# A change to a kernel

A Trainium2 kernel in raw Bass. Each change is traced through the code before it is run; then its result is given, and at the end why.

## The inputs

From the reference program:

~~~python
kernel_name = 'mk_vit_tower_d1_tok_img4096_r4_0de3b4'
~~~

The reference program's inputs, by name, type and shape:

~~~text
x: float32 [64, 128, 64, 2]
L0_tok_log_dt: float32 [128]
L0_tok_B: float32 [128, 64, 2]
L0_tok_inv_A_real: float32 [128, 64]
L0_tok_A_imag: float32 [128, 64]
L0_attn_wq: float32 [1024, 1024]
L0_attn_wk: float32 [256, 1024]
L0_attn_wv: float32 [256, 1024]
L0_attn_wo: float32 [1024, 1024]
L0_ffn_W_base: float32 [1024, 1024]
L0_ffn_b_base: float32 [1024]
L0_ffn_lora_A: float32 [16, 8, 1024]
L0_ffn_lora_B: float32 [16, 1024, 8]
L0_ffn_router_W: float32 [16, 1024]
L0_ffn_router_b: float32 [16]
L0_ffn_domain_prior: float32 [16]
L0_ffn_active: int32 [4]
~~~

## The kernel

This version passes the check below. Parts that the changes do not touch are left out, as marked.

~~~python
import math
from contextlib import ExitStack
import concourse.bass as bass
import numpy as np
from concourse import mybir
P = 128
ALU = mybir.AluOpType
ACT = mybir.ActivationFunctionType
AX_X = mybir.AxisListType.X
F32 = mybir.dt.float32
F16 = mybir.dt.float16
I32 = mybir.dt.int32
CB, T, NS, D = 64, 128, 64, 1024
L0 = 256
L1 = D // L0
CH = 8
NCH = T // CH
HQ, HKV, HD = 32, 8, 32
GR = HQ // HKV
KC = D // P
NQKV = (HQ + 2 * HKV) * HD
NQ, NO = NQKV // P, D // P
NE, NA, R = 16, 4, 8
AR = NA * R + NA
ROUND = 12582912.0
TURN = 6.2831850
XS = 512.0
LSHIFT = 2.0 ** -20
EPS = 1e-5
NEG = -3e38
SCALING = 2.0
C_ID, C_Q, C_L0, C_MASK, C_COS, C_SIN, C_E = 0, 128, 129, 385, 513, 545, 577
C_DR = C_E + 1
C_OWN = C_DR + R
C_ONE = C_OWN + 1
C_ALL = C_ONE + 1
# ... lines 37 to 52 left out
def token_kernel(nc, sem, x, log_dt, b_re_im, inv_a, a_imag, const, ident, w, tok_h):
    with ExitStack() as ctx:
        def sb(name, shape, dt=F32):
            return ctx.enter_context(nc.sbuf_tensor(name, shape, dt))
        def pb(name, shape, dt=F32):
            return ctx.enter_context(nc.psum_tensor(name, shape, dt))
# ... lines 59 to 70 left out
        wmag = sb("wmag", [P, L1 - 1, NS])
        wre = sb("wre", [P, L1 - 1, NS])
        wim = sb("wim", [P, L1 - 1, NS])
        tmp = sb("tmp", [P, 18, NS])
        gre = sb("gre", [P, L1, NS])
        gim = sb("gim", [P, L1, NS])
        mix = sb("mix", [P, 6, L1 - 1, NS])
        NT = 2 * L1 + 2
        tab_h = sb("tab_h", [P, NT, P])
        tab_c = tab_h[:, :, :].rearrange("p t (n a) -> p a t n", a=2)
        tab = sb("tab", [P, NT, P])
        tabc = sb("tabc", [P, 2, NT, CH])
        xc = sb("xc", [P, 2, CH // 2, NS, 2])
        xs = sb("xs", [P, 2, CH // 2, NS, 2])
        u = sb("u", [P, 2, CH, L0])
        k = sb("k", [P, CH, L0])
        v = sb("v", [P, 2, CH, L0])
        z = sb("z", [P, 2, CH, L1, CB])
        c2 = sb("c2", [P, CH, CB])
        z2 = sb("z2", [P, CH, L1, CB])
        part_max = sb("part_max", [P, NCH])
        kout = ctx.enter_context(nc.sbuf_tensor("kout", [P, 2, 4, 2, L0], F32, side="right"))
        ct1 = pb("ct1", [P, 2, CH, CB])
        ct2 = pb("ct2", [P, 2, CH, CB])
        kps = [pb(f"kps{i}", [P, 2, L0]) for i in range(4)]
# ... lines 96 to 98 left out
        s_kst = w["k_stored"]
        s_at = sem("act_table_step")
        s_dt = sem("dve_table_step")
# ... lines 102 to 105 left out
        s_tabc = sem("chunk_tables")
        s_swap = sem("x_swapped")
        s_ct = sem("c_turned")
        s_u = sem("turns_ready")
        s_k = sem("whole_turns")
        s_f = sem("fraction_ready")
        s_e = sem("decay_ready")
        s_sin = sem("sine_ready")
        s_v = sem("v_ready")
        s_c2 = sem("second_c_copied")
        s_z1 = sem("z_first")
        s_z2 = sem("z_second")
        s_z = sem("z_ready")
        s_kp = sem("k_in_psum")
        s_part = sem("maxima_of_parts")
        s_kev = sem("k_copied")
        x_v = x.rearrange("c (j e) n r -> e c j (n r)", e=2)
        out_v = tok_h.rearrange("c h (q e l) -> e c h q l", e=2, l=L0)
        def chunks(eng, body):
            body(-1, 1)
            body(0, 0)
            body(1, 1)
            with eng.Fori(1, NCH // 2 - 2) as pair:
                body(pair * 2, 0)
                body(pair * 2 + 1, 1)
            for ch in range(NCH - 4, NCH):
                body(ch, ch % 2)
        def exists(ch):
            return not isinstance(ch, int) or 0 <= ch < NCH
        def by_step(c):
            return c.unsqueeze(2).to_broadcast([P, CH, L1, CB])
        def by_column(row, r):
            return tabc[:, r, row:row + L1].rearrange("p m h -> p h m").unsqueeze(3).to_broadcast([P, CH, L1, CB])
        block = ctx.enter_context(nc.Block())
        @block.sync
        def _(sp):
            sp.dma_start(const[:, :], ident).then_inc(s_tabin, 16)
            sp.dma_start(ldt[:, :], log_dt.rearrange("(h a) -> h a", a=1)).then_inc(s_tabin, 16)
            sp.dma_start(iar[:, :], inv_a).then_inc(s_tabin, 16)
            sp.dma_start(aim[:, :], a_imag).then_inc(s_tabin, 16)
            sp.dma_start(bri[:, :, :], b_re_im).then_inc(s_tabin, 16)
            def load_x(ch, r):
                for e in range(2):
                    sp.dma_start(xc[e * CB:(e + 1) * CB, r],
                                 x_v[e, :, bass.ds(ch * (CH // 2), CH // 2), :]).then_inc(s_xin[r], 16)
            load_x(0, 0)
            load_x(1, 1)
            at = 0
            for name in ("wq", "wk", "wv"):
                n = w[name].shape[0] // P
                sp.dma_start(w["raw_a"][:, at:at + n], w[name].rearrange("(i p) k -> p i k", p=P)).then_inc(w["qkv_in"], 16)
                at += n
            def body(ch, r):
                if not exists(ch):
                    return
                if exists(ch + 2):
                    sp.wait_ge(s_ct, ch + 1)
                    load_x(ch + 2, r)
                for g in range(CH // 4):
                    sp.wait_ge(s_kev, ch * CH + g * 4 + 4)
                    for e in range(2):
                        sp.dma_start(out_v[e, :, bass.ds(ch * CH + g * 4, 4)],
                                     kout[e * CB:(e + 1) * CB, g % 2]).then_inc(s_kst[g % 2], 16)
            chunks(sp, body)
        @block.gpsimd
        def _(pool):
            def swap(ch, r):
                pool.wait_ge(s_xin[r], (ch - r) * 16 + 32)
                if exists(ch - 2):
                    pool.wait_ge(s_ct, ch - 1)
                for a in range(2):
                    ins = nc.gpsimd.tensor_tensor(xs[:, r, :, :, a], xc[:, r, :, :, 1 - a],
                                                  const[:, C_ONE:C_ONE + 1].unsqueeze(1).to_broadcast([P, CH // 2, NS]), ALU.mult)
                ins.then_inc(s_swap, 1)
            def body(ch, r):
                if not exists(ch):
                    pool.wait_ge(s_tabin, 80)
                    swap(0, 0)
                    swap(1, 1)
                if not exists(ch + 1):
                    return
                nxt = 1 - r
                pool.wait_ge(s_c2, ch + 2)
                pool.wait_ge(s_tabc, ch + 2)
                if exists(ch):
                    pool.wait_ge(s_z, ch + 1)
                nc.gpsimd.tensor_tensor(z2[:, :], by_step(c2[:, :, :]), by_column(L1, nxt), ALU.mult).then_inc(s_z2, 1)
                pool.wait_ge(s_z2, ch + 2)
                pool.wait_ge(s_z1, ch + 2)
                nc.gpsimd.tensor_tensor(z[:, nxt], z[:, nxt], z2[:, :], ALU.add).then_inc(s_z, 1)
                if exists(ch) and exists(ch + 2):
                    swap(ch + 2, r)
            chunks(pool, body)
            pool.wait_ge(w["s_mx"], 1)
            nc.gpsimd.partition_all_reduce(w["mxa"][:, 0:1], w["mx"][:, 0:1], P,
                                           bass.bass_isa.ReduceOp.max).then_inc(w["s_all"], 1)
        @block.scalar
        def _(act):
            def step(ins):
                ins.then_inc(s_at, 1)
            act.wait_ge(s_tabin, 80)
            step(nc.scalar.activation(dt[:, :], ldt[:, :], ACT.Exp))
            step(nc.scalar.activation(ear[:, :], iar[:, :], ACT.Exp))
            act.wait_ge(s_dt, 1)
            step(nc.scalar.activation(e0[:, :], re[:, :], ACT.Exp))
            step(nc.scalar.activation(th[:, :], re[:, :], ACT.Tanh, scale=0.5))
            for m in range(1, L1):
                step(nc.scalar.activation(wmag[:, m - 1], re[:, :], ACT.Exp, scale=float(m * L0)))
            act.wait_ge(s_dt, 11)
            step(nc.scalar.activation(sines[:, :, :], turns[:, :, :], ACT.Sin, scale=TURN))
            for h in range(HQ):
                at = h // 16 * 512 + h % GR * P + h // GR % 4 * HD
                act.dma_start(w["raw_b"][:, :, at:at + HD],
                             w["wo"].rearrange("(i p) k -> p i k", p=P)[:, :, h * HD:(h + 1) * HD]).then_inc(w["wo_in"], 16)
            act.wait_ge(s_tt, 2)
            half = NT // 2
            for i in range(2):
                nc.scalar.activation(tab[:, i * half:(i + 1) * half, :],
                                     tps[i][:, :, :, :].rearrange("p r a b -> p (r a b)")[:, 0:half * P]
                                     .rearrange("p (a b) -> p a b", b=P), ACT.Copy).then_inc(s_tev, 1)
            def body(ch, r):
                def decay(nxt):
                    act.wait_ge(s_tabc, ch + 2)
                    if exists(ch - 1):
                        act.wait_ge(s_kp, ch * CH)
                    for h in range(CH):
                        ins = nc.scalar.activation(v[:, nxt, h], const[:, C_L0:C_L0 + L0], ACT.Exp,
                                                   scale=tabc[:, nxt, NT - 2, h:h + 1])
                    ins.then_inc(s_e, 1)
                def sine(nxt):
                    act.wait_ge(s_f, ch + 2)
                    nc.scalar.activation(u[:, nxt], u[:, nxt], ACT.Sin, scale=TURN).then_inc(s_sin, 1)
                def copies(h0, h1):
                    for h in range(h0, h1):
                        act.wait_ge(s_kp, ch * CH + h + 1)
                        if h % 4 == 0 and (not isinstance(ch, int) or ch >= 1):
                            act.wait_ge(s_kst[h // 4 % 2], ch * 32)
                        nc.scalar.activation(kout[:, h // 4 % 2, h % 4], kps[h % 4][:, :, :], ACT.Copy).then_inc(s_kev, 1)
                parts = (decay, sine) if r else (sine, decay)
                if exists(ch + 1):
                    act.wait_ge(s_ct, ch + 2)
                    if exists(ch):
                        act.wait_ge(s_z2, ch + 1)
                    nc.scalar.activation(c2[:, :, :], ct2[:, 1 - r], ACT.Copy).then_inc(s_c2, 1)
                    parts[0](1 - r)
                if exists(ch):
                    copies(0, 3)
                if exists(ch + 1):
                    parts[1](1 - r)
                if exists(ch):
                    copies(3, CH)
            chunks(act, body)
        @block.vector
        def _(dve):
            n = [0]
            def step(ins):
                n[0] += 1
                ins.then_inc(s_dt, 1)
                dve.wait_ge(s_dt, n[0])
            V = nc.vector
            TS, TT, STT = V.tensor_scalar, V.tensor_tensor, V.scalar_tensor_tensor
            dve.wait_ge(s_tabin, 80)
            dve.wait_ge(s_at, 2)
            step(TS(re[:, :], ear[:, :], dt[:, 0:1], -1.0, ALU.mult, ALU.mult))
            step(TS(turns[:, 0], aim[:, :], dt[:, 0:1], 1.0 / (2 * math.pi), ALU.mult, ALU.mult))
            step(TS(turns[:, 1], turns[:, 0], 0.5, None, ALU.mult))
            for m in range(1, L1):
                step(TS(turns[:, 2 * m], turns[:, 0], float(m * L0), None, ALU.mult))
                step(TS(turns[:, 2 * m + 1], turns[:, 0], float(m * L0), 0.25, ALU.mult, ALU.add))
            step(TS(tab_c[:, 0, NT - 1], turns[:, 0], 1.0, None, ALU.mult))
            TS(whole[:, :, :], turns[:, :, :], ROUND, -ROUND, ALU.add, ALU.add).then_inc(s_whole, 1)
            dve.wait_ge(s_whole, 1)
            step(TT(turns[:, :, :], turns[:, :, :], whole[:, :, :], ALU.subtract))
# ... lines 279 to 321 left out
            step(V.tensor_copy(tab_c[:, 1, NT - 2], re[:, :]))
            V.tensor_copy(tab_c[:, 1, NT - 1], tab_c[:, 0, NT - 1]).then_inc(s_tabh, 1)
            dve.wait_ge(s_tev, 2)
            def body(ch, r):
                nxt = 1 - r
                if exists(ch + 1):
                    if exists(ch - 1):
                        dve.wait_ge(s_e, ch)
                        dve.wait_ge(s_z2, ch)
                    V.tensor_copy(tabc[:, nxt], tab[:, :, bass.ds((ch + 1) * CH, CH)]).then_inc(s_tabc, 1)
                    dve.wait_ge(s_tabc, ch + 2)
                    for h in range(CH):
                        ins = TS(u[:, nxt, h], const[:, C_L0:C_L0 + L0], tabc[:, nxt, NT - 1, h:h + 1],
                                 const[:, C_Q:C_Q + 1], ALU.mult, ALU.add)
                    ins.then_inc(s_u, 1)
                    dve.wait_ge(s_u, ch + 2)
                    TS(k[:, :], u[:, nxt], ROUND, -ROUND, ALU.add, ALU.add).then_inc(s_k, 1)
                    dve.wait_ge(s_k, ch + 2)
                    TT(u[:, nxt], u[:, nxt], k[:, :], ALU.subtract).then_inc(s_f, 1)
                if exists(ch):
                    dve.wait_ge(s_e, ch + 1)
                    dve.wait_ge(s_sin, ch + 1)
                    TT(v[:, r], v[:, r], u[:, r], ALU.mult).then_inc(s_v, 1)
                if exists(ch + 1):
                    dve.wait_ge(s_ct, ch + 2)
                    if exists(ch - 1):
                        dve.wait_ge(s_kp, ch * CH)
                    TT(z[:, nxt], by_step(ct1[:, nxt]), by_column(0, nxt), ALU.mult).then_inc(s_z1, 1)
                if exists(ch):
                    if not isinstance(ch, int) or ch < 2:
                        dve.wait_ge(w["qkv_in"], 48)
                    n_part = NQ * D // NCH
                    V.tensor_reduce(part_max[:, bass.ds(ch, 1)],
                                    w["raw_a"][:, :, :].rearrange("p i k -> p (i k)")[:, bass.ds(ch * n_part, n_part)],
                                    AX_X, ALU.max, apply_absolute_value=True).then_inc(s_part, 1)
            chunks(dve, body)
            dve.wait_ge(s_part, NCH)
            V.tensor_reduce(w["mx"][:, 0:1], part_max[:, :], AX_X, ALU.max).then_inc(w["s_mx"], 1)
        @block.tensor
        def _(pe):
            idt = const[:, C_ID:C_ID + P]
            pe.wait_ge(s_tabh, 1)
            for i in range(NT):
                half = NT // 2
                ps = tps[i // half][:, :, :, :].rearrange("p r a b -> p (r a b)")
                ins = nc.tensor.transpose(ps[:, i % half * P:(i % half + 1) * P], tab_h[:, i], idt)
                if i % half == half - 1:
                    ins.then_inc(s_tt, 1)
            pe.wait_ge(s_tev, 2)
            def turn_c(ch, r):
                pe.wait_ge(s_swap, ch + 1)
                if exists(ch - 2):
                    pe.wait_ge(s_z1, ch - 1)
                    pe.wait_ge(s_c2, ch - 1)
                for j in range(CH // 2):
                    for src, dst in ((xc, ct1), (xs, ct2)):
                        ins = nc.tensor.transpose(dst[:, r, 2 * j:2 * j + 2].rearrange("p a b -> p (a b)"),
                                                  src[:, r, j], idt)
                ins.then_inc(s_ct, 1)
            def body(ch, r):
                if exists(ch):
                    pe.wait_ge(s_z, ch + 1)
                    pe.wait_ge(s_v, ch + 1)
                    for h in range(CH):
                        if h >= 4 or exists(ch - 1):
                            pe.wait_ge(s_kev, ch * CH + (h - 3))
                        for q in range(2):
                            ins = nc.tensor.matmul(kps[h % 4][:, q], z[:, r, h, 2 * q:2 * q + 2].rearrange("p a b -> p (a b)"),
                                                   v[:, r, h], start=True, stop=True)
                        ins.then_inc(s_kp, 1)
                    if exists(ch + 2):
                        turn_c(ch + 2, r)
                else:
                    turn_c(0, 0)
                    turn_c(1, 1)
            chunks(pe, body)
S_QKV, S_O, S_B, S_AR, S_LB, U_SC, U_O, U_B, U_AR, U_L, P_QKV, P_O, P_B, P_AR, P_LB, N_SCALES = range(16)
def prepare_weights(nc, sem, w, keep):
    with ExitStack() as ctx:
        def sb(name, shape, dt=F32):
            return ctx.enter_context(nc.sbuf_tensor(name, shape, dt))
        def pb(name, shape, dt=F32):
            return ctx.enter_context(nc.psum_tensor(name, shape, dt))
        const, id16, scal, minus_half = keep["const"], keep["id16"], keep["scal"], keep["minus_half"]
        raw_a, raw_b = w["raw_a"], w["raw_b"]
        spare = keep["b_lo"][:, :, :].rearrange("p c n -> p (c n)").bitcast(F32).rearrange("p (i n) -> p i n", i=4)
# ... lines 408 to 418 left out
        ring = [pb(f"wt{i}", [P, 4, P]) for i in range(4)]
# ... lines 420 to 422 left out
        s_in = [w["qkv_in"], w["wo_in"], sem("w_base_loaded"), sem("lora_b_loaded")]
# ... lines 424 to 447 left out
        TENSOR = {"qkv": 0, "o": 1, "b": 2}
        J_HOT, J_AR, J_LB, J_PICK, J_END = 14, 16, 2 * NQ, 2 * NQ + 6, 2 * NQ + 2 * NO
        block = ctx.enter_context(nc.Block())
        @block.sync
        def _(sp):
            for done in w["k_stored"]:
                sp.wait_ge(done, T // 8 * 32)
            sp.dma_start(la[:, :], w["lora_a"].rearrange("e r k -> (e r) k")).then_inc(s_small, 16)
            sp.dma_start(rw[:, :], w["router_w"]).then_inc(s_small, 16)
            sp.dma_start(acti[:, :], w["active"].rearrange("(o a) -> o a", o=1).to_broadcast([P, NA])).then_inc(s_small, 16)
            sp.dma_start(prb[:, 0:1], w["prior"].rearrange("(e o) -> e o", o=1)).then_inc(s_small, 16)
            sp.dma_start(prb[:, 1:2], w["router_b"].rearrange("(e o) -> e o", o=1)).then_inc(s_small, 16)
            sp.dma_start(keep["bias"][:, :], w["b_base"].rearrange("(o n) -> o n", o=1).to_broadcast([P, D])).then_inc(s_small, 16)
            for c in range(KC):
                sp.dma_start(lb[:, c], w["lora_b"][:, c * P:(c + 1) * P, :].rearrange("e o r -> o e r")).then_inc(s_in[3], 16)
            half = NO // 2
            for i in range(2):
                sp.wait_ge(s_wt, 2 * half * (i + 1))
                sp.dma_start(raw_a[:, i * half:(i + 1) * half],
                             w["wb"][i * half * P:(i + 1) * half * P].rearrange("(i p) k -> p i k", p=P)).then_inc(s_in[2], 16)
        @block.gpsimd
        def _(pool):
            nc.gpsimd.memset(minus_half[:, :], -0.5)
            nc.gpsimd.memset(keep["shift"][:, :], LSHIFT).then_inc(s_cst, 1)
            for i in (1, 2):
                pool.wait_ge(s_lmx, i)
                nc.gpsimd.partition_all_reduce(mxa[:, i:i + 1], mx[:, i:i + 1], P, bass.bass_isa.ReduceOp.max).then_inc(s_all, 1)
            pool.wait_ge(s_lmx, 4)
            nc.gpsimd.partition_all_reduce(mxa[:, 3:5], mx[:, 3:5], P, bass.bass_isa.ReduceOp.max).then_inc(s_all, 1)
        @block.scalar
        def _(act):
            nc.scalar.activation(id16[:, :], const[:, C_ID:C_ID + P], ACT.Copy).then_inc(s_cst, 1)
            def high(j):
                raw, i, a, name = jobs[j]
                if i == 0 and a == 0:
                    act.wait_ge(s_scal[TENSOR[name]], 1)
                act.wait_ge(s_wt, j + 1)
                nc.scalar.activation(keep[name + "_hi"][:, 4 * a:4 * a + 4, i * P:(i + 1) * P], ring[j % 4][:, :, :],
                                     ACT.Copy, scale=scal[:, S_QKV + TENSOR[name]:S_QKV + TENSOR[name] + 1]).then_inc(s_whi, 1)
            for j in range(J_LB):
                high(j)
            act.wait_ge(s_lbt, 1)
            nc.scalar.activation(lbt[:, :], ps_b[:, :, :].rearrange("p a b -> p (a b)"), ACT.Copy).then_inc(s_lbt, 1)
            for j in range(J_LB, J_END):
                high(j)
            act.wait_ge(s_pr, 1)
            nc.scalar.activation(prs[:, :], prs[:, :], ACT.Ln).then_inc(s_pr, 1)
            act.wait_ge(s_scal[3], 1)
            act.wait_ge(s_ps, 3)
            nc.scalar.activation(keep["lbs"][:, :], ps_b[:, :, :].rearrange("p a b -> p (a b)"), ACT.Copy,
                                 scale=scal[:, S_LB:S_LB + 1]).then_inc(s_lbt, 1)
            nc.scalar.activation(keep["ar_hi"][:, :, :], ps_ar[:, :, :], ACT.Copy,
                                 scale=scal[:, S_AR:S_AR + 1]).then_inc(s_lbt, 1)
            for j in range(J_END, len(jobs)):
                high(j)
        @block.vector
        def _(dve):
            V = nc.vector
            TS, TT, STT = V.tensor_scalar, V.tensor_tensor, V.scalar_tensor_tensor
            n = [0]
            k = [0]
            def scale_step(ins):
                n[0] += 1
                ins.then_inc(s_sc, 1)
                dve.wait_ge(s_sc, n[0])
            def hot_step(ins):
                k[0] += 1
                ins.then_inc(s_hot, 1)
                dve.wait_ge(s_hot, k[0])
            def absmax(col, src):
                V.tensor_reduce(mx[:, col:col + 1], src, mybir.AxisListType.XY, ALU.max,
                                apply_absolute_value=True).then_inc(s_lmx, 1)
            def powers(c0, c1):
                m, p, s = mxa[:, c0:c1], scal[:, P_QKV + c0:P_QKV + c1], scal[:, c0:c1]
                scale_step(TS(m, m, 2.0 ** -20, None, ALU.max))
                scale_step(TS(p.bitcast(I32), m.bitcast(I32), 0x7F800000, None, ALU.bitwise_and))
                scale_step(TS(s.bitcast(I32), p.bitcast(I32), -1.0, float((127 + 14 + 127) << 23), ALU.mult, ALU.add))
            def col(i):
                return scal[:, i:i + 1]
            def low(j):
                raw, i, a, name = jobs[j]
                dve.wait_ge(s_whi, j + 1)
                cut = (slice(None), slice(4 * a, 4 * a + 4), slice(i * P, (i + 1) * P))
                STT(keep[name + "_lo"][cut], ring[j % 4][:, :, :], col(S_QKV + TENSOR[name]), keep[name + "_hi"][cut],
                    ALU.mult, ALU.subtract).then_inc(s_wlo, 1)
            dve.wait_ge(s_all, 1)
            powers(0, 1)
            scale_step(TT(col(U_SC), col(P_QKV), col(P_QKV), ALU.mult))
            TS(col(U_SC), col(U_SC), -1.0 / math.sqrt(HD) / 64.0, None, ALU.mult).then_inc(s_scal[0], 1)
            for j in range(J_HOT):
                low(j)
# ... lines 539 to 545 left out
            for i in range(2):
                ins = TS(prw[:, i], const[0:NE, C_L0:C_L0 + P], 0.0, prb[:, i:i + 1], ALU.mult, ALU.add)
            ins.then_inc(s_sel, 1)
            dve.wait_ge(s_in[1], 16 * HQ)
            absmax(1, raw_b[:, :, :])
            for j in range(J_HOT, 2 * NQ):
                low(j)
            dve.wait_ge(s_all, 2)
            powers(1, 2)
            STT(col(U_O), col(P_QKV), 2.0 ** -17, col(P_O), ALU.mult, ALU.mult).then_inc(s_scal[1], 1)
            dve.wait_ge(s_ps, 1)
            TS(prs[:, :], ps_p[:, 0], 1e-12, None, ALU.add).then_inc(s_pr, 1)
            for j in range(2 * NQ, J_LB + 2):
                low(j)
            dve.wait_ge(s_in[2], 32)
            absmax(2, raw_a[:, 0:NO, :])
            for j in range(J_LB + 2, J_PICK):
# ... lines 563 to 569 left out
            powers(2, 3)
            TS(col(U_B), col(P_B), 2.0 ** -14 / XS, None, ALU.mult).then_inc(s_scal[2], 1)
            powers(3, 5)
            scale_step(TS(col(U_AR), col(P_AR), 2.0 ** -14 / XS, None, ALU.mult))
            STT(col(U_L), col(P_AR), SCALING * 2.0 ** -17, col(P_LB), ALU.mult, ALU.mult).then_inc(s_scal[3], 1)
            dve.wait_ge(s_pr, 2)
            TT(keep["lp"][:, :], prs[:, :], ps_p[:, 1], ALU.add)
# ... lines 577 to 585 left out
        def _(pe):
            idt = const[:, C_ID:C_ID + P]
            def turn(j):
                raw, i, a, name = jobs[j]
                if i == 0 and a == 0:
                    pe.wait_ge(s_in[TENSOR[name]], {"qkv": 48, "o": 16 * HQ, "b": 32}[name])
                if j >= 4:
                    pe.wait_ge(s_wlo, j - 3)
                for c in range(4):
                    ins = nc.tensor.transpose(ring[j % 4][:, c], raw[:, i, (4 * a + c) * P:(4 * a + c + 1) * P], idt)
                ins.then_inc(s_wt, 1)
            for j in range(J_AR):
                turn(j)
            pe.wait_ge(s_sel, 1)
            for i in range(2):
                ins = nc.tensor.matmul(ps_p[:, i], prw[:, i], hot[:, :], start=True, stop=True)
            ins.then_inc(s_ps, 1)
            for c in range(KC):
                turn(J_AR + c)
                nc.tensor.matmul(ps_ar[:, c, 0:NA * R], la[:, c * P:(c + 1) * P],
                                 sel[:, 0].rearrange("p a r -> p (a r)"), start=True, stop=True)
                ins = nc.tensor.matmul(ps_ar[:, c, NA * R:AR], rw[:, c * P:(c + 1) * P], hot[:, :], start=True, stop=True)
            ins.then_inc(s_ps, 1)
            pe.wait_ge(s_in[3], 16 * KC)
            for c in range(KC):
                ins = nc.tensor.transpose(ps_b[:, c // 4, c % 4 * P:(c % 4 + 1) * P], lb[:, c].rearrange("p e r -> p (e r)"), idt)
            ins.then_inc(s_lbt, 1)
            for j in range(J_LB, J_PICK):
                turn(j)
            pe.wait_ge(s_lbt, 2)
            for i in range(2):
                ins = nc.tensor.matmul(ps_b[:, i], sel[:, :, :, :].rearrange("p i a r -> p (i a r)"),
                                       lbt[:, i * 512:(i + 1) * 512], start=True, stop=True)
            ins.then_inc(s_ps, 1)
            for j in range(J_PICK, len(jobs)):
                turn(j)
def tower(nc, sem, tok_h, keep, out):
    with ExitStack() as ctx:
        def sb(name, shape, dt=F32):
            return ctx.enter_context(nc.sbuf_tensor(name, shape, dt))
        def pb(name, shape, dt=F32):
            return ctx.enter_context(nc.psum_tensor(name, shape, dt))
        const, id16, scal, minus_half, shift = (keep[k] for k in ("const", "id16", "scal", "minus_half", "shift"))
# ... lines 629 to 711 left out
        s_z = sem("z_scaled")
# ... lines 713 to 717 left out
        s_v = sem("v_taken")
# ... lines 719 to 724 left out
        MADE = {"k": 1, 0: 2, 1: 3, 2: 4, 3: 5}
        TURNED = {0: 1, 1: 2, "k": 3, 2: 4, 3: 5}
        def turns(eng, turn):
            for b in range(-2, 3):
                turn(b, b >= 0, b >= -1, True, b >= 1, b >= 2)
            with eng.Fori(3, CB - 2) as b:
                turn(b, True, True, True, True, True)
            for b in range(CB - 2, CB + 2):
                turn(b, b < CB, b < CB - 1, False, b <= CB, True)
        def some(n):
            return not isinstance(n, int) or n > 0
        def await_(eng, s, n):
            if some(n):
                eng.wait_ge(s, n)
        block = ctx.enter_context(nc.Block())
        @block.sync
        def _(sp):
            def turn(b, attention, qkv, norm, rest, finish):
                if norm:
                    await_(sp, s_xn, b + 2)
                    sp.dma_start(hin[:, :], tok_h[bass.ds(b + 2, 1)].rearrange("o t k -> (o t) k")).then_inc(s_hin, 16)
                if finish:
                    sp.wait_ge(s_lev, (b - 1) * 2)
                    sp.dma_start(out[bass.ds(b - 2, 1)].rearrange("o t k -> (o t) k"), r[:, :]).then_inc(s_out, 16)
                if attention:
                    await_(sp, s_wev, b * 2)
                    sp.dma_start(hres[:, :], tok_h[bass.ds(b, 1)].rearrange("o t k -> (o t) k")).then_inc(s_hres, 16)
            turns(sp, turn)
            sp.wait_ge(s_out, CB * 16)
        @block.gpsimd
        def _(pool):
            def turn(b, attention, qkv, norm, rest, finish):
                def normalise(u):
                    pool.wait_ge(s_rec, b * 8 + (u + 1))
                    pool.wait_ge(s_exp, b * 8 + (u + 1))
                    p = probs[:, u % 2]
                    nc.gpsimd.tensor_tensor(p, p, rsum[:, u % 2].unsqueeze(2).to_broadcast([P, GR, T]),
                                            ALU.mult).then_inc(s_norm, 1)
                def rope(j):
                    n, a, hs = b + 1, j % 2, 8 if j == 0 else 16
                    pool.wait_ge(s_rope, n * 3 + (j + 1))
                    nc.gpsimd.tensor_tensor(rope_a[:, a, 0:hs], rope_a[:, a, 0:hs], rope_b[:, a, 0:hs],
                                            ALU.add).then_inc(s_rope2, 1)
                if attention:
                    normalise(0)
                if norm:
                    pool.wait_ge(s_bn1, (b + 2) * 4 + 4)
                    nc.gpsimd.tensor_tensor(rstd1[:, :], var1[:, :], minus_half[:, :], ALU.pow).then_inc(s_rstd1, 1)
                if attention:
                    pool.wait_ge(s_vev, b + 1)
                    await_(pool, s_pv, b * 2)
                    nc.gpsimd.tensor_tensor(v_cur[:, :], v_next[:, :], shift[:, :].to_broadcast([P, HKV * HD]),
                                            ALU.mult).then_inc(s_v, 1)
                    normalise(1)
                    normalise(2)
                if qkv:
                    rope(0)
                if attention:
                    normalise(3)
                if rest:
                    pool.wait_ge(s_bn2, b * 4)
                    nc.gpsimd.tensor_tensor(rstd2[:, :], var2[:, :], minus_half[:, :], ALU.pow).then_inc(s_rstd2, 1)
                if attention:
                    normalise(4)
                if qkv:
                    rope(1)
                if attention:
                    normalise(5)
                if qkv:
                    rope(2)
                if attention:
                    normalise(6)
                if rest:
                    pool.wait_ge(s_yn, b)
                    nc.gpsimd.tensor_tensor(r[:, :], r[:, :], keep["bias"][:, :], ALU.add).then_inc(s_bias, 1)
                if attention:
                    normalise(7)
            turns(pool, turn)
        @block.scalar
        def _(act):
            A = nc.scalar.activation
# ... lines 806 to 816 left out
                def copy_turned(c, u):
                    act.wait_ge(s_turn, c * 8 + (u + 1))
                    if u >= 4 or some(c):
                        act.wait_ge(s_pv, c * 2 + u // 4)
                    A(probs_t[:, u % 4], turned[:, :, :].rearrange("p g t -> p (g t)"), ACT.Copy).then_inc(s_tev, 1)
                def attention_high(c, a):
                    act.wait_ge(s_pv, c * 2 + (a + 1))
                    await_(act, s_w, c * 2)
                    A(at_hi[:, a], pv[:, :, :], ACT.Copy).then_inc(s_ahi, 1)
# ... lines 826 to 837 left out
                def copy_stack(of, c):
                    at = 4 if c == "k" else c
                    act.wait_ge(s_st, of * 5 + TURNED[c])
                    if some(of):
                        act.wait_ge(s_score, of * 8 - (8 - min(2 * at + 2, 8)))
                    A(stack[:, at], bank_a[0 if c == 2 else 1][:, :].bitcast(F16).rearrange("p (h t) -> p h t", t=T),
                      ACT.Copy).then_inc(s_sev, 1)
                def high(dst, bank, i, ready, count, free, used, done):
                    act.wait_ge(ready, count + (i + 1))
                    await_(act, free, used)
                    A(dst[:, 4 * i:4 * i + 4], bank[:, :].rearrange("p (c t) -> p c t", c=4), ACT.Copy).then_inc(done, 1)
                def x_high(i):
                    high(xt_hi, bank_a[0], i, s_xt, m * 2, s_q, m * 2, s_xhi)
                def y_high(i):
                    high(yt_hi, bank_b[i], i, s_yt, p * 2, s_ff, p * 2, s_yhi)
# ... lines 853 to 916 left out
        def _(dve):
            V = nc.vector
            TS, TT, STT = V.tensor_scalar, V.tensor_tensor, V.scalar_tensor_tensor
            def col(i):
                return scal[:, i:i + 1]
# ... lines 922 to 932 left out
                def invert(u):
                    dve.wait_ge(s_exp, b * 8 + (u + 1))
                    if u >= 2 or some(b):
                        dve.wait_ge(s_norm, b * 8 + (u - 1))
                    V.reciprocal(rsum[:, u % 2], sums[:, u % 2]).then_inc(s_rec, 1)
                def attention_low(c, a):
                    dve.wait_ge(s_ahi, c * 2 + (a + 1))
                    await_(dve, s_w, c * 2)
                    TT(at_lo[:, a], pv[:, :, :], at_hi[:, a], ALU.subtract).then_inc(s_alo, 1)
# ... lines 942 to 981 left out
                def low(dst, hi, bank, i, s_hi, count, done):
                    dve.wait_ge(s_hi, count + (i + 1))
                    TT(dst[:, 4 * i:4 * i + 4], bank[:, :].rearrange("p (c t) -> p c t", c=4), hi[:, 4 * i:4 * i + 4],
                       ALU.subtract).then_inc(done, 1)
                def add_wo(i):
                    dve.wait_ge(s_w, p * 2 + (i + 1))
                    if i == 0:
                        dve.wait_ge(s_hres, b * 16)
                        await_(dve, s_out, p * 16)
                    cut = slice(i * 512, (i + 1) * 512)
                    STT(r[:, cut], bank_b[1 - i][:, :], col(U_O), hres[:, cut], ALU.mult, ALU.add).then_inc(s_wev, 1)
                    dve.wait_ge(s_wev, p * 2 + (i + 1))
                def add_out(i, bank, scale, ready, before, count, done):
                    dve.wait_ge(ready, f * 2 + (i + 1))
                    dve.wait_ge(before, count)
                    cut = slice(i * 512, (i + 1) * 512)
                    STT(r[:, cut], bank[:, :], col(scale), r[:, cut], ALU.mult, ALU.add).then_inc(done, 1)
# ... lines 999 to 1097 left out
        def _(pe):
            MM = nc.tensor.matmul
# ... lines 1100 to 1111 left out
                def turn_probs(c, u):
                    pe.wait_ge(s_norm, c * 8 + (u + 1))
                    if u > 0 or some(c):
                        pe.wait_ge(s_tev, c * 8 + u)
                    for g in range(GR):
                        ins = nc.tensor.transpose(turned[:, g], probs[:, u % 2, g], idt)
                    ins.then_inc(s_turn, 1)
# ... lines 1119 to 1131 left out
                def dense(bank, lhs, name, cols, part, done):
                    hi, lo = keep[name + "_hi"], keep[name + "_lo"]
                    for c in range(4 * part, 4 * part + 4):
                        for i, (x, w) in enumerate(((lhs[0], hi), (lhs[0], lo), (lhs[1], hi))):
                            ins = MM(bank, x(c), w[:, c, cols], start=(c == 0 and i == 0), stop=(c == KC - 1 and i == 2))
                    if part == 1:
                        ins.then_inc(done, 1)
                def by_chunk(t):
                    return lambda c: t[:, c]
# ... lines 1141 to 1143 left out
                def kv(part):
                    if part == 0:
                        pe.wait_ge(s_xhi, n * 2 + 2)
                        pe.wait_ge(s_xlo, n * 2 + 2)
                        if some(n):
                            pe.wait_ge(s_sev, b * 5 + TURNED[2])
                    dense(bank_a[0][:, :], xt, "qkv", slice(1024, 1536), part, s_kv)
                def q(j, part):
                    if j == 0 and part == 0:
                        await_(pe, s_sev, n * 5)
                    elif part == 0:
                        pe.wait_ge(s_rope, n * 3 + 1)
                        pe.wait_ge(s_vev, n + 1)
                    dense(bank_a[1 - j][:, :], xt, "qkv", slice(j * 512, (j + 1) * 512), part, s_q)
                def wo(j, part):
                    if j == 0 and part == 0:
                        pe.wait_ge(s_ahi, p * 2 + 2)
                        pe.wait_ge(s_alo, p * 2 + 2)
                    if part == 0 and some(p):
                        pe.wait_ge(s_lev, p * 2 - (1 - j))
                    dense(bank_b[1 - j][:, :], at, "o", slice(j * 512, (j + 1) * 512), part, s_w)
# ... lines 1165 to 1172 left out
                def turn_norm(src, bank, i, done):
                    for c in range(4):
                        ins = nc.tensor.transpose(bank[:, c * T:(c + 1) * T], src[:, (4 * i + c) * P:(4 * i + c + 1) * P], idt)
                    ins.then_inc(done, 1)
                def ffn(j, part):
                    dense(bank_b[1 - j][:, :], yt, "b", slice(j * 512, (j + 1) * 512), part, s_ff)
                def lora(j):
                    pe.wait_ge(s_fev, f * 2 + (j + 1))
                    MM(bank_b[1 - j][:, :], zt[:, :], keep["lbs"][:, j * 512:(j + 1) * 512],
                       start=True, stop=True).then_inc(s_lo, 1)
# ... lines 1183 to 1285 left out
def vit_tower_kernel(nc, x, log_dt, b_re_im, inv_a, a_imag, wq, wk, wv, wo, wb, b_base, lora_a, lora_b,
                     router_w, router_b, prior, active, const_in, out):
    tok_h = nc.dram_tensor("tok_h", [CB, T, D], F32).ap()
    with ExitStack() as ctx:
        def sem(name):
            return ctx.enter_context(nc.semaphore(name))
        def sb(name, shape, dt=F32):
            return ctx.enter_context(nc.sbuf_tensor(name, shape, dt))
        const = sb("const", [P, C_ALL])
        raw_scope = ctx.enter_context(ExitStack())
        raw_a = raw_scope.enter_context(nc.sbuf_tensor("raw_a", [P, NQ, D], F32, side="right"))
        raw_b = raw_scope.enter_context(nc.sbuf_tensor("raw_b", [P, NO, D], F32, side="right"))
        weights = {"wq": wq, "wk": wk, "wv": wv, "wo": wo, "wb": wb, "b_base": b_base, "lora_a": lora_a,
                   "lora_b": lora_b, "router_w": router_w, "router_b": router_b, "prior": prior, "active": active,
                   "raw_a": raw_a, "raw_b": raw_b, "qkv_in": sem("qkv_loaded"), "wo_in": sem("wo_loaded"),
                   "k_stored": [sem(f"k_stored{i}") for i in range(2)],
                   "mx": sb("mx", [P, 5]), "mxa": sb("mxa", [P, 5]), "s_mx": sem("maxima_by_partition"),
                   "s_all": sem("maxima")}
        token_kernel(nc, sem, x, log_dt, b_re_im, inv_a, a_imag, const, const_in, weights, tok_h)
        keep = {"const": const, "id16": sb("id16", [P, P], F16), "scal": sb("scal", [P, N_SCALES]),
                "minus_half": sb("minus_half", [P, 1]), "shift": sb("shift", [P, 1]),
                "bias": sb("bias", [P, D]), "lp": sb("lp", [P, NA]),
                "lbs": sb("lbs", [P, D], F16)}
        for name, cols in (("qkv", NQKV), ("o", D), ("b", D), ("ar", AR)):
            for part in ("hi", "lo"):
                keep[f"{name}_{part}"] = sb(f"{name}_{part}", [P, KC, cols], F16)
        prepare_weights(nc, sem, weights, keep)
        raw_scope.close()
        tower(nc, sem, tok_h, keep, out)
_INS = ['x', 'L0_tok_log_dt', 'L0_tok_B', 'L0_tok_inv_A_real', 'L0_tok_A_imag', 'L0_attn_wq', 'L0_attn_wk', 'L0_attn_wv',
        'L0_attn_wo', 'L0_ffn_W_base', 'L0_ffn_b_base', 'L0_ffn_lora_A', 'L0_ffn_lora_B', 'L0_ffn_router_W',
        'L0_ffn_router_b', 'L0_ffn_domain_prior', 'L0_ffn_active']
def kernel(**inputs):
# ... lines 1319 to 1324 left out
    for name in _INS:
        a = _np.ascontiguousarray(inputs[name])
        arrays[f"in_{name}_dram"] = a
        args.append(nc.dram_tensor(f"in_{name}_dram", a.shape, _mybir.dt.from_np(a.dtype), kind="ExternalInput").ap())
    arrays["constants_dram"] = constants()
    args.append(nc.dram_tensor("constants_dram", (P, C_ALL), F32, kind="ExternalInput").ap())
    args.append(nc.dram_tensor("out_0_dram", (CB, T, D), F32, kind="ExternalOutput").ap())
# ... lines 1332 to 1335 left out
~~~

## The check

Each version is built for the chip and then run in the instruction-level simulator with its race detector on. The run must end, and the outputs must be finite and agree with the reference within bounds. A version can fail by a data race, a semaphore race, a deadlock, NaN or inf, wrong values, a read of memory that it has not written, or a refusal by the build. The simulator fills memory that was never written with NaN and refuses most reads of bytes that still belong to an earlier tile. The race detector takes semaphore waits and drains, with what follows from them, as order. Queue order serves between TensorE's matmuls and transposes, except in the row-tile case below; on another engine it does not order a compute instruction's write after an earlier compute instruction's read, whatever the distance. It also counts as data races, when nothing orders them, two engines on one PSUM bank and 32-partition quadrant, reads included; two matmuls from different row tiles of one tiling mode into one bank and quadrant; and two Pool instructions in which different Q7 cores both read or both write the same 16 partitions, the cores being counted from each operand's start partition. A wait on an engine's compute instruction covers its earlier compute instructions. Most reads of SBUF or PSUM bytes last written under another tensor's name are refused, padding included.

## Change 1, to the kernel above

~~~diff
--- before.py
+++ after.py
@@ -71,10 +71,8 @@
         wmag = sb("wmag", [P, L1 - 1, NS])
         wre = sb("wre", [P, L1 - 1, NS])
         wim = sb("wim", [P, L1 - 1, NS])
-        tmp = sb("tmp", [P, 18, NS])
         gre = sb("gre", [P, L1, NS])
         gim = sb("gim", [P, L1, NS])
-        mix = sb("mix", [P, 6, L1 - 1, NS])
         NT = 2 * L1 + 2
         tab_h = sb("tab_h", [P, NT, P])
         tab_c = tab_h[:, :, :].rearrange("p t (n a) -> p a t n", a=2)
@@ -83,11 +81,14 @@
         xc = sb("xc", [P, 2, CH // 2, NS, 2])
         xs = sb("xs", [P, 2, CH // 2, NS, 2])
         u = sb("u", [P, 2, CH, L0])
-        k = sb("k", [P, CH, L0])
+        k = sb("k", [P, CH, L0], I32)
+        qb = sb("qb", [P, 1])
         v = sb("v", [P, 2, CH, L0])
         z = sb("z", [P, 2, CH, L1, CB])
-        c2 = sb("c2", [P, CH, CB])
-        z2 = sb("z2", [P, CH, L1, CB])
+        z2 = sb("z2", [P, 2, CH, L1, CB])
+        spare = z2[:, :].rearrange("p a h l c -> p a (h l c)")
+        tmp = spare[:, 0, 0:18 * NS].rearrange("p (i n) -> p i n", n=NS)
+        mix = spare[:, 1, 0:18 * NS].rearrange("p (i m n) -> p i m n", i=6, n=NS)
         part_max = sb("part_max", [P, NCH])
         kout = ctx.enter_context(nc.sbuf_tensor("kout", [P, 2, 4, 2, L0], F32, side="right"))
         ct1 = pb("ct1", [P, 2, CH, CB])
@@ -106,15 +107,12 @@
         s_tabc = sem("chunk_tables")
         s_swap = sem("x_swapped")
         s_ct = sem("c_turned")
-        s_u = sem("turns_ready")
         s_k = sem("whole_turns")
         s_f = sem("fraction_ready")
         s_e = sem("decay_ready")
         s_sin = sem("sine_ready")
         s_v = sem("v_ready")
-        s_c2 = sem("second_c_copied")
-        s_z1 = sem("z_first")
-        s_z2 = sem("z_second")
+        s_z12 = sem("z_parts")
         s_z = sem("z_ready")
         s_kp = sem("k_in_psum")
         s_part = sem("maxima_of_parts")
@@ -155,18 +153,28 @@
                 n = w[name].shape[0] // P
                 sp.dma_start(w["raw_a"][:, at:at + n], w[name].rearrange("(i p) k -> p i k", p=P)).then_inc(w["qkv_in"], 16)
                 at += n
+            def load_wo(h):
+                to = h // 16 * 512 + h % GR * P + h // GR % 4 * HD
+                sp.dma_start(w["raw_b"][:, :, to:to + HD],
+                             w["wo"].rearrange("(i p) k -> p i k", p=P)[:, :, h * HD:(h + 1) * HD]).then_inc(w["wo_in"], 16)
+            def store(c):
+                for g in range(CH // 4):
+                    sp.wait_ge(s_kev, c * CH + g * 4 + 4)
+                    for e in range(2):
+                        sp.dma_start(out_v[e, :, bass.ds(c * CH + g * 4, 4)],
+                                     kout[e * CB:(e + 1) * CB, g % 2]).then_inc(s_kst[g % 2], 16)
             def body(ch, r):
-                if not exists(ch):
-                    return
-                if exists(ch + 2):
-                    sp.wait_ge(s_ct, ch + 1)
-                    load_x(ch + 2, r)
-                for g in range(CH // 4):
-                    sp.wait_ge(s_kev, ch * CH + g * 4 + 4)
-                    for e in range(2):
-                        sp.dma_start(out_v[e, :, bass.ds(ch * CH + g * 4, 4)],
-                                     kout[e * CB:(e + 1) * CB, g % 2]).then_inc(s_kst[g % 2], 16)
-            chunks(sp, body)
+                if exists(ch + 3):
+                    sp.wait_ge(s_ct, ch + 2)
+                    load_x(ch + 3, 1 - r)
+                if exists(ch):
+                    load_wo(2 * ch)
+                    load_wo(2 * ch + 1)
+                if exists(ch - 1):
+                    store(ch - 1)
+            for ch in range(-1, NCH):
+                body(ch, ch % 2)
+            store(NCH - 1)
         @block.gpsimd
         def _(pool):
             def swap(ch, r):
@@ -182,19 +190,12 @@
                     pool.wait_ge(s_tabin, 80)
                     swap(0, 0)
                     swap(1, 1)
-                if not exists(ch + 1):
-                    return
-                nxt = 1 - r
-                pool.wait_ge(s_c2, ch + 2)
-                pool.wait_ge(s_tabc, ch + 2)
-                if exists(ch):
-                    pool.wait_ge(s_z, ch + 1)
-                nc.gpsimd.tensor_tensor(z2[:, :], by_step(c2[:, :, :]), by_column(L1, nxt), ALU.mult).then_inc(s_z2, 1)
-                pool.wait_ge(s_z2, ch + 2)
-                pool.wait_ge(s_z1, ch + 2)
-                nc.gpsimd.tensor_tensor(z[:, nxt], z[:, nxt], z2[:, :], ALU.add).then_inc(s_z, 1)
-                if exists(ch) and exists(ch + 2):
-                    swap(ch + 2, r)
+                else:
+                    pool.wait_ge(s_z12, ch + 1)
+                    pool.wait_ge(s_v, ch + 1)
+                    nc.gpsimd.tensor_tensor(z[:, r], z[:, r], z2[:, r], ALU.add).then_inc(s_z, 1)
+                if exists(ch + 3):
+                    swap(ch + 3, 1 - r)
             chunks(pool, body)
             pool.wait_ge(w["s_mx"], 1)
             nc.gpsimd.partition_all_reduce(w["mxa"][:, 0:1], w["mx"][:, 0:1], P,
@@ -211,18 +212,20 @@
             step(nc.scalar.activation(th[:, :], re[:, :], ACT.Tanh, scale=0.5))
             for m in range(1, L1):
                 step(nc.scalar.activation(wmag[:, m - 1], re[:, :], ACT.Exp, scale=float(m * L0)))
-            act.wait_ge(s_dt, 11)
+            act.wait_ge(s_dt, 12)
             step(nc.scalar.activation(sines[:, :, :], turns[:, :, :], ACT.Sin, scale=TURN))
-            for h in range(HQ):
-                at = h // 16 * 512 + h % GR * P + h // GR % 4 * HD
-                act.dma_start(w["raw_b"][:, :, at:at + HD],
-                             w["wo"].rearrange("(i p) k -> p i k", p=P)[:, :, h * HD:(h + 1) * HD]).then_inc(w["wo_in"], 16)
             act.wait_ge(s_tt, 2)
             half = NT // 2
             for i in range(2):
                 nc.scalar.activation(tab[:, i * half:(i + 1) * half, :],
                                      tps[i][:, :, :, :].rearrange("p r a b -> p (r a b)")[:, 0:half * P]
                                      .rearrange("p (a b) -> p a b", b=P), ACT.Copy).then_inc(s_tev, 1)
+            def copies(c, h0, h1):
+                for h in range(h0, h1):
+                    act.wait_ge(s_kp, c * CH + h + 1)
+                    if h % 4 == 0 and (not isinstance(c, int) or c >= 1):
+                        act.wait_ge(s_kst[h // 4 % 2], c * 32)
+                    nc.scalar.activation(kout[:, h // 4 % 2, h % 4], kps[h % 4][:, :, :], ACT.Copy).then_inc(s_kev, 1)
             def body(ch, r):
                 def decay(nxt):
                     act.wait_ge(s_tabc, ch + 2)
@@ -234,27 +237,17 @@
                     ins.then_inc(s_e, 1)
                 def sine(nxt):
                     act.wait_ge(s_f, ch + 2)
-                    nc.scalar.activation(u[:, nxt], u[:, nxt], ACT.Sin, scale=TURN).then_inc(s_sin, 1)
-                def copies(h0, h1):
-                    for h in range(h0, h1):
-                        act.wait_ge(s_kp, ch * CH + h + 1)
-                        if h % 4 == 0 and (not isinstance(ch, int) or ch >= 1):
-                            act.wait_ge(s_kst[h // 4 % 2], ch * 32)
-                        nc.scalar.activation(kout[:, h // 4 % 2, h % 4], kps[h % 4][:, :, :], ACT.Copy).then_inc(s_kev, 1)
-                parts = (decay, sine) if r else (sine, decay)
+                    nc.scalar.activation(u[:, nxt], u[:, nxt], ACT.Sin, bias=qb[:, 0:1], scale=TURN).then_inc(s_sin, 1)
+                if exists(ch - 1):
+                    copies(ch - 1, 0, CH if r else 4)
                 if exists(ch + 1):
-                    act.wait_ge(s_ct, ch + 2)
-                    if exists(ch):
-                        act.wait_ge(s_z2, ch + 1)
-                    nc.scalar.activation(c2[:, :, :], ct2[:, 1 - r], ACT.Copy).then_inc(s_c2, 1)
-                    parts[0](1 - r)
-                if exists(ch):
-                    copies(0, 3)
+                    (decay if r else sine)(1 - r)
+                if exists(ch - 1) and not r:
+                    copies(ch - 1, 4, CH)
                 if exists(ch + 1):
-                    parts[1](1 - r)
-                if exists(ch):
-                    copies(3, CH)
+                    (sine if r else decay)(1 - r)
             chunks(act, body)
+            copies(NCH - 1, 0, CH)
         @block.vector
         def _(dve):
             n = [0]
@@ -267,6 +260,7 @@
             dve.wait_ge(s_tabin, 80)
             dve.wait_ge(s_at, 2)
             step(TS(re[:, :], ear[:, :], dt[:, 0:1], -1.0, ALU.mult, ALU.mult))
+            step(TS(qb[:, :], const[:, C_Q:C_Q + 1], TURN, None, ALU.mult))
             step(TS(turns[:, 0], aim[:, :], dt[:, 0:1], 1.0 / (2 * math.pi), ALU.mult, ALU.mult))
             step(TS(turns[:, 1], turns[:, 0], 0.5, None, ALU.mult))
             for m in range(1, L1):
@@ -327,17 +321,17 @@
                 if exists(ch + 1):
                     if exists(ch - 1):
                         dve.wait_ge(s_e, ch)
-                        dve.wait_ge(s_z2, ch)
                     V.tensor_copy(tabc[:, nxt], tab[:, :, bass.ds((ch + 1) * CH, CH)]).then_inc(s_tabc, 1)
                     dve.wait_ge(s_tabc, ch + 2)
                     for h in range(CH):
-                        ins = TS(u[:, nxt, h], const[:, C_L0:C_L0 + L0], tabc[:, nxt, NT - 1, h:h + 1],
+                        ins = TS(k[:, h], const[:, C_L0:C_L0 + L0], tabc[:, nxt, NT - 1, h:h + 1],
                                  const[:, C_Q:C_Q + 1], ALU.mult, ALU.add)
-                    ins.then_inc(s_u, 1)
-                    dve.wait_ge(s_u, ch + 2)
-                    TS(k[:, :], u[:, nxt], ROUND, -ROUND, ALU.add, ALU.add).then_inc(s_k, 1)
+                    ins.then_inc(s_k, 1)
                     dve.wait_ge(s_k, ch + 2)
-                    TT(u[:, nxt], u[:, nxt], k[:, :], ALU.subtract).then_inc(s_f, 1)
+                    for h in range(CH):
+                        ins = STT(u[:, nxt, h], const[:, C_L0:C_L0 + L0], tabc[:, nxt, NT - 1, h:h + 1], k[:, h],
+                                  ALU.mult, ALU.subtract)
+                    ins.then_inc(s_f, 1)
                 if exists(ch):
                     dve.wait_ge(s_e, ch + 1)
                     dve.wait_ge(s_sin, ch + 1)
@@ -345,8 +339,10 @@
                 if exists(ch + 1):
                     dve.wait_ge(s_ct, ch + 2)
                     if exists(ch - 1):
+                        dve.wait_ge(s_z, ch)
                         dve.wait_ge(s_kp, ch * CH)
-                    TT(z[:, nxt], by_step(ct1[:, nxt]), by_column(0, nxt), ALU.mult).then_inc(s_z1, 1)
+                    TT(z[:, nxt], by_step(ct1[:, nxt]), by_column(0, nxt), ALU.mult)
+                    TT(z2[:, nxt], by_step(ct2[:, nxt]), by_column(L1, nxt), ALU.mult).then_inc(s_z12, 1)
                 if exists(ch):
                     if not isinstance(ch, int) or ch < 2:
                         dve.wait_ge(w["qkv_in"], 48)
@@ -371,29 +367,28 @@
             def turn_c(ch, r):
                 pe.wait_ge(s_swap, ch + 1)
                 if exists(ch - 2):
-                    pe.wait_ge(s_z1, ch - 1)
-                    pe.wait_ge(s_c2, ch - 1)
+                    pe.wait_ge(s_z12, ch - 1)
                 for j in range(CH // 2):
                     for src, dst in ((xc, ct1), (xs, ct2)):
                         ins = nc.tensor.transpose(dst[:, r, 2 * j:2 * j + 2].rearrange("p a b -> p (a b)"),
                                                   src[:, r, j], idt)
                 ins.then_inc(s_ct, 1)
             def body(ch, r):
-                if exists(ch):
-                    pe.wait_ge(s_z, ch + 1)
-                    pe.wait_ge(s_v, ch + 1)
-                    for h in range(CH):
-                        if h >= 4 or exists(ch - 1):
-                            pe.wait_ge(s_kev, ch * CH + (h - 3))
-                        for q in range(2):
-                            ins = nc.tensor.matmul(kps[h % 4][:, q], z[:, r, h, 2 * q:2 * q + 2].rearrange("p a b -> p (a b)"),
-                                                   v[:, r, h], start=True, stop=True)
-                        ins.then_inc(s_kp, 1)
-                    if exists(ch + 2):
-                        turn_c(ch + 2, r)
-                else:
+                if not exists(ch):
                     turn_c(0, 0)
                     turn_c(1, 1)
+                    return
+                if exists(ch + 2):
+                    turn_c(ch + 2, r)
+                pe.wait_ge(s_z, ch + 1)
+                pe.wait_ge(s_v, ch + 1)
+                for h in range(CH):
+                    if h >= 4 or exists(ch - 1):
+                        pe.wait_ge(s_kev, ch * CH + (h - 3))
+                    for q in range(2):
+                        ins = nc.tensor.matmul(kps[h % 4][:, q], z[:, r, h, 2 * q:2 * q + 2].rearrange("p a b -> p (a b)"),
+                                               v[:, r, h], start=True, stop=True)
+                    ins.then_inc(s_kp, 1)
             chunks(pe, body)
 S_QKV, S_O, S_B, S_AR, S_LB, U_SC, U_O, U_B, U_AR, U_L, P_QKV, P_O, P_B, P_AR, P_LB, N_SCALES = range(16)
 def prepare_weights(nc, sem, w, keep):
~~~

### Trace

1. The hunks in order.
 - Buffers: `tmp` and `mix` become views of `z2`, which grows to two slots. `k` becomes I32, `qb` [P,1] is new, and `c2` goes.
 - Semaphores: `s_u`, `s_c2`, `s_z1`, `s_z2` go and `s_z12` comes.
 - Sync: unrolled over ch = -1..15. It loads x three chunks ahead, issues the wo loads, and stores one chunk late.
 - Pool: only the add `z += z2` and `swap(ch + 3, 1 - r)`.
 - Scalar: `act.wait_ge(s_dt, 12)`, no wo loads, no c2 copy, copies one chunk late, Sin with `bias=qb`.
 - Vector: the qb step, k by 8 TS, u by 8 STT, both z products.
 - Tensor: `turn_c` waits `s_z12` and runs before the matmuls.

2. Sizes. One z2 slot is 8·4·64 = 2048 floats. tmp takes 18·64 = 1152, and mix 6·3·64 = 1152 with m = 3, as before. Space drops 4608 + 4608 + 2048 bytes and gains 8192 plus a small qb, so it shrinks. All accesses go under the name z2.

3. Does the first z2 product race with setup uses of tmp and mix? The setup vector lines 279 to 321 are left out. The printed Pool, Scalar and Tensor streams use neither name. The vector stream ends setup with `.then_inc(s_tabh, 1)`; PE waits `s_tabh`, Scalar waits `s_tt`, and vector waits `s_tev, 2`. That chain covers the earlier vector instructions before `body(-1)` writes z2.

4. Setup count. Old steps before the sines: re 1, turns 2 and 3, the m loop 4 to 9, tab_c 10, subtract 11. With qb at step 2, the subtract is 12, matching `act.wait_ge(s_dt, 12)`. The wait for 1 still means re. qb is written before any `s_f`, and Sin waits `s_f`, so the bias is written and visible.

5. Vector reuse of k. STT of chunk ch reads k in body(ch-1), and TS of chunk ch+1 writes it in body(ch). Between them stands `dve.wait_ge(s_tabc, ch + 2)` on a copy issued after that STT, and a wait on a compute instruction covers the engine's earlier compute instructions. TS to STT has `s_k`. The removed `s_u` wait had stood between the 8 TS that wrote u and the rounding TS that read it, and that rounding TS is gone.

6. u[nxt] for chunk ch+1 replaces chunk ch-1. Its Sin was awaited in body(ch-1) by `s_sin, ch`, and the product v·u is covered by the same `s_tabc` wait.

7. tabc[nxt]: is removing `dve.wait_ge(s_z2, ch)` safe? Pool no longer reads tabc. Scalar's decay is covered by `s_e, ch`. The vector z and z2 products of chunk ch-1 sit in body(ch-2), before the copy that body(ch-1) awaits with `s_tabc, ch + 1`. Covered.

8. z and z2 slots. Writing chunk ch+1 into nxt needs Pool's add and PE's matmuls of chunk ch-1 finished. `dve.wait_ge(s_z, ch)` and `dve.wait_ge(s_kp, ch * CH)` say that: at ch = 1, s_z ≥ 1 and s_kp ≥ 8. The first product carries no increment, but `s_z12` on the second covers it. Pool waits `s_z12, ch + 1` and PE waits `s_z`, so the chain holds.

9. PSUM. ct1 and ct2 are 4096 bytes each, one bank per slot. The vector engine reads slot nxt for chunk ch+1 after `s_ct, ch + 2`. PE's `turn_c(ch + 2, r)` writes the other bank, after `s_z12 ≥ ch + 1`, when chunk ch has been read. Scalar no longer reads ct2 in the loop. Each product has one PSUM input, and the Trainium skill's PSUM page allows one for VectorE.

10. x ring. At ch = -1, r = 1: Sync waits `s_ct ≥ 1` and loads chunk 2 into slot 0. Pool swap(2, 0) waits `s_xin[0] ≥ 64` and `s_ct ≥ 1`. `s_ct ≥ 1` implies swap(0) done, as PE waited `s_swap`. Middle, ch = 6: chunk 9 into slot 1, s_ct ≥ 8, s_xin[1] ≥ 160; loads 1, 3, 5, 7, 9 give 5·32 = 160. Last: ch = 12 handles chunk 15. The full count is always awaited, so two loads on one semaphore cannot confuse.

11. wo. Heads 2ch and 2ch+1 for ch = 0..15 give 32 loads, 512 increments, the `16 * HQ` that prepare_weights awaits. The same columns are written, into raw_b, which nothing here reads.

12. Stores. store(0..14) runs inside and store(15) after. Each bank gets 32 per chunk, so copies(c) waiting c·32 agrees, and the final 16·32 = 512 equals `T // 8 * 32`. Scalar copies chunk ch-1 in body(ch), and chunk 15 after the loop.

13. Could the shifted copies deadlock? At ch = 1 Scalar runs copies(0, 0, 8): s_kp 1..8.
 - PE body(0) first does turn_c(2): s_swap 3 and s_z12 1, from Pool body(-1) and vector body(-1).
 - Then s_z 1 and s_v 1: decay(0) and sine(0) are in Scalar body(-1), and the vector product is in body(0) before its `s_ct` wait.
 - For even ch Scalar does copies 0..3, then Sin, then 4..7. The last matmul h = 7 needs s_kev for h = 3 only. Sin needs `s_f` from the top of vector body(ch), which is reached after vector body(ch-1) has `s_kp ≥ (ch-1)·8`; those matmuls are of chunk ch-2, fed by the previous Scalar body.
 - Sync waits `s_ct ≥ ch + 2` before store(ch-1). turn_c(ch+1) precedes the matmuls of ch-1 on PE and needs only swap(ch+1), from Pool body(ch-2), and s_z12 ≥ ch.
 Tail: turn_c(15) in body(13), then matmuls only. No cycle.

14. v[nxt] is rewritten by decay after `s_kp, ch * CH`, unchanged. kps reuse keeps `s_kev`.

15. Values: is k the nearest integer? TS computes L·turn + q in fp32 and writes I32. The Trainium skill does not say how fp32 converts to int32. With rounding to nearest, u + q stays within half a turn; with truncation it reaches a full turn. The sine of a whole-turn-shifted argument is the same mathematically, but the table's accuracy outside half a turn is unstated.

16. The phase: old u = L·turn + q − k; new u = L·turn − k, with Sin of TURN·u + TURN·q. These are equal up to rounding. If q is a quarter turn (`constants` is left out), adding it to a product of some hundreds is exact on that grid, so k matches u. At u = −0.75 separate rounding of TURN·u can land one fp32 step past TURN/2, about 1e-7 past π, while a fused add does not. The ScalarE page states one fused multiply-add with a single rounding. The STT form `(L·scalar) − k` has legal SBUF operands, and integer inputs convert to fp32.

17. Ranking. No order, count or slot fails in printed lines. The remaining risk is the I32 conversion and the Sin range, neither decided by the code. The riskiest new access is the vector write of z2[nxt] over Pool's read, closed by `dve.wait_ge(s_z, ch)`. The forecast is a pass.

Verdict before the run: it passes the check (chance of passing: 80 in 100).

### Result

The version passed the check. It also gave the right result on a Trainium2 chip.

## Why change 1 passed

A near version was refused by the build:

~~~text
AssertionError: ran out of SBUF while allocating tensor kout (dt.float32[128, 2, 4, 2, 256]); need 16384B, have 15808B (base=131616, top=147424)
  line 1323, in kernel: vit_tower_kernel(nc, *args)
  line 1295, in vit_tower_kernel: token_kernel(nc, sem, x, log_dt, b_re_im, inv_a, a_imag, const, const_in, weights, tok_h)
  line 92, in token_kernel: kout = ctx.enter_context(nc.sbuf_tensor("kout", [P, 2, 4, 2, L0], F32, side="right"))
~~~

From that version to this one (the hunks that bear on the fault; 5 others are left out):

~~~diff
--- before.py
+++ after.py
@@ -72,8 +72,6 @@
         wre = sb("wre", [P, L1 - 1, NS])
         wim = sb("wim", [P, L1 - 1, NS])
-        tmp = sb("tmp", [P, 18, NS])
         gre = sb("gre", [P, L1, NS])
         gim = sb("gim", [P, L1, NS])
-        mix = sb("mix", [P, 6, L1 - 1, NS])
         NT = 2 * L1 + 2
         tab_h = sb("tab_h", [P, NT, P])
@@ -89,4 +87,7 @@
         z = sb("z", [P, 2, CH, L1, CB])
         z2 = sb("z2", [P, 2, CH, L1, CB])
+        spare = z2[:, :].rearrange("p a h l c -> p a (h l c)")
+        tmp = spare[:, 0, 0:18 * NS].rearrange("p (i n) -> p i n", n=NS)
+        mix = spare[:, 1, 0:18 * NS].rearrange("p (i m n) -> p i m n", i=6, n=NS)
         part_max = sb("part_max", [P, NCH])
         kout = ctx.enter_context(nc.sbuf_tensor("kout", [P, 2, 4, 2, L0], F32, side="right"))
~~~

The easiest place to break is space. `z2 = sb("z2", [P, 2, CH, L1, CB])` adds 8192 bytes per partition, while dropping `c2` returns only 2048. The near version kept `tmp` and `mix` as buffers of their own, and the build refused `kout`: need 16384, have 15808, short by 576.

The lines that keep it right make both names views of `z2`: `tmp = spare[:, 0, 0:18 * NS]...` and `mix = spare[:, 1, 0:18 * NS]...`. Each removed buffer held 1152 floats, 4608 bytes, so 9216 return. The room for `kout` becomes 15808 + 9216 = 25024, which leaves 8640 (computed, not run). Each view takes 1152 of a slot's 2048 floats, so both fit.

The sharing must also be safe in time. The last setup step on the vector engine carries `s_tabh`; PE waits on it, Scalar waits `s_tt`, and the vector engine waits `dve.wait_ge(s_tev, 2)` before the first `z2` product. A wait on a compute instruction covers the engine's earlier compute instructions, by the check's rule. The printed Pool, Scalar and Tensor streams never name `tmp` or `mix`.

The capacity rule comes from the message, the sizes from the code.

The trace in hindsight. Step 2 decided the risk that the near version met: 4608 + 4608 + 2048 = 11264 bytes go and 8192 plus `qb` come. Step 3 closed the sharing in time. Steps 4 and 10 to 13 recount correctly: 12 vector steps, 160 for chunk 9, 512 for both `wo_in` and the stores. Step 3 rested in part on the left-out vector setup, step 16 on `constants`, and step 15 left the fp32 to I32 conversion open. The simulator pass settles steps 15 and 16 for these inputs there; the right result on the chip settles them separately for that run.

To carry over. When a change doubles a buffer and lays setup scratch inside it, add up the bytes per partition against the space left, check that each view fits its slot, and find the wait that puts the last scratch use before the first new write.
